# A change to a kernel

A Trainium2 kernel in raw Bass. Each change is traced through the code before it is run; then its result is given, and at the end why.

## The inputs

From the reference program:

~~~python
kernel_name = 'mk_gnn_preln_d4_gnn_r8_5c6352'
~~~

The reference program's inputs, by name, type and shape:

~~~text
x: float32 [3750, 256]
src: int32 [63750]
dst: int32 [63750]
edge_attr_64: float32 [63750, 64]
edge_type_8: int32 [63750]
L0_gnn_conv_weights: float32 [8, 4, 256, 64]
L0_gnn_attn_l: float32 [8, 4, 64]
L0_gnn_attn_r: float32 [8, 4, 64]
L0_gnn_h_bias: float32 [256]
L1_gnn_W: float32 [256, 10]
L1_gnn_bias: float32 [10]
L1_gnn_cluster_emb: float32 [10, 256]
L2_gnn_eps: float32 []
L2_gnn_ee_w1: float32 [64, 256]
L2_gnn_ee_b1: float32 [256]
L2_gnn_ee_w2: float32 [256, 256]
L2_gnn_ee_b2: float32 [256]
L2_gnn_w1: float32 [256, 1024]
L2_gnn_b1: float32 [1024]
L2_gnn_g1: float32 [1024]
L2_gnn_be1: float32 [1024]
L2_gnn_w2: float32 [1024, 1024]
L2_gnn_b2: float32 [1024]
L2_gnn_g2: float32 [1024]
L2_gnn_be2: float32 [1024]
L2_gnn_w3: float32 [1024, 256]
L2_gnn_b3: float32 [256]
L2_gnn_bn_g: float32 [256]
L2_gnn_bn_b: float32 [256]
L3_gnn_gamma: float32 [256]
L3_gnn_beta: float32 [256]
L3_gnn_W_l: float32 [256, 256]
L3_gnn_b_l: float32 [256]
L3_gnn_W_r: float32 [256, 256]
~~~

## The kernel

This version passes the check below. Parts that the changes do not touch are left out, as marked.

~~~python
from contextlib import ExitStack
import concourse.bass as bass
from concourse import mybir
P = 128
F32 = mybir.dt.float32
BF16 = mybir.dt.bfloat16
I32 = mybir.dt.int32
ALU = mybir.AluOpType
ACT = mybir.ActivationFunctionType
AX = mybir.AxisListType.X
DVE = mybir.EngineType.DVE
PE = mybir.EngineType.PE
# ... lines 13 to 26 left out
def gnn(nc, x, src, dst, edge_attr, edge_type, conv_w, attn_l, attn_r, h_bias, gcn_w, gcn_b, cluster,
        eps, ee_w1, ee_b1, ee_w2, ee_b2, w1, b1, g1, be1, w2, b2, g2, be2, w3, b3, bn_g, bn_b,
        gamma, beta, w_l, b_l, w_r, out):
    N, D = x.shape
# ... lines 31 to 37 left out
    NT = -(-N // P)
    NJ = NT // 2
    NTAIL = N - (NT - 1) * P
    NPAD = NT * P
    LB, LT = 4, 125
    T = LB * LT
# ... lines 44 to 47 left out
    AW = NPAD + 40
# ... lines 49 to 55 left out
    feat_d = nc.dram_tensor("feat_d", (NPAD, R * RW), F32).ap()
    h2_d = nc.dram_tensor("h2_d", (NPAD, D), F32).ap()
    AD = 512 + NPAD
# ... lines 59 to 62 left out
    a_d = nc.dram_tensor("a_d", (NPAD, AD), BF16).ap()
    rel_d = nc.dram_tensor("rel_d", (T * P,), BF16).ap()
    key_d = nc.dram_tensor("key_d", (T * P,), F32).ap()
    xb_d = nc.dram_tensor("xb_d", (NPAD, D), F32).ap()
    with ExitStack() as ctx:
# ... lines 68 to 71 left out
        PS = ctx.enter_context(nc.psum_tensor("PS", [P, 8, 512], F32))
        X = sb("X", [P, NT, D])
        SUMS = sb("SUMS", [P, 5, AW])
        SL = sb("SL", [P, 10, D])
        OHB = sb("OHB", [P, 1280])
        AL = sb("AL", [P, 2048])
        BG = sb("BG", [P, 15872])
# ... lines 79 to 88 left out
        EW2 = sb("EW2", [P, 2, D])
# ... lines 90 to 99 left out
        COL = sb("COL", [P, 16])
# ... lines 101 to 103 left out
        QC = sb("QC", [LT, 4, LB])
        QI = sb("QI", [LT, 2, LB], I32)
        ONES = sb("ONES", [P, P])
        ACC, HS = SUMS[:, 0:3, :], SUMS[:, 3:5, :]
        AG = SUMS[:, 1:3, :]
        DEG = SUMS[:, 0, :]
        B2C, B1C, CSUM, CB2, SC2 = COL[:, 0:2], COL[:, 2:4], COL[:, 4:6], COL[:, 6:8], COL[:, 8:9]
        ACF = ACC.rearrange("p a n -> p (a n)")
        HSF = HS.rearrange("p a n -> p (a n)")
# ... lines 113 to 144 left out
        DEN = OHB[:, 0:NT * (H + 1)].rearrange("p (t c) -> p t c", t=NT)
        RDN = OHB[:, 1024:1024 + NT * H].rearrange("p (t h) -> p t h", h=H)
# ... lines 147 to 156 left out
        BROW = OHB[0:1, 320:320 + T]
        RING = BG[:, 0:3 * NB * RW].rearrange("p (i k n) -> p i k n", i=3, k=NB)
        HT = BG[:, 0:2 * NPAD].rearrange("p (c n) -> p c n", c=2)
        SA = BG[:, 2 * NPAD:15872]
        RB = [v.bitcast(BF16).rearrange("p (h e) -> p h e", h=2) for v in (SA[:, 6144:6784], SA[:, 7296:7936])]
        QR = SA[0:1, 6784:6784 + T].bitcast(I32)
        TMP = OHB[:, 0:10 * RH].rearrange("p (h n) -> p h n", h=2)
# ... lines 164 to 170 left out
        OH = OHB[:, :].rearrange("p (k n) -> p k n", k=10)
        OHBF = OHB[:, :].bitcast(BF16).rearrange("p (k n two) -> p k n two", k=10, two=2)
        EA = [XF[:, 3688 + 256 * i:3944 + 256 * i].rearrange("p (k n) -> p k n", k=4) for i in range(3)]
        EAT = [XF[0:ED + 1, 4456 + 512 * i:4968 + 512 * i].rearrange("p (k n) -> p k n", k=4) for i in range(2)]
        HM = [XF[:, 5480 + 1024 * i:6504 + 1024 * i].rearrange("p (k n) -> p k n", k=4) for i in range(2)]
        FIRST = BG[0:LT, 3584:3584 + LB * NPAD // 2].bitcast(BF16).rearrange("p (b n) -> p b n", b=LB)
        OWN, OWNR = (BG[0:LT, 11264 + LB * K * i:11264 + LB * K * (i + 1)].rearrange("p (b k) -> p b k", b=LB)
                     for i in range(2))
        OWN3 = BG[0:LT, 11344:11344 + LB * K3 // 2].bitcast(BF16).rearrange("p (b a k) -> p b a k", b=LB, a=3)
        TILE0 = BG[0:LT, 11404:11404 + NT]
        ZOWN = BG[:, 11464:11464 + NT * K].rearrange("p (t k) -> p t k", k=K)
        YS = BG[:, 12300:12300 + NT * K3 // 2].bitcast(BF16).rearrange("p (t a k) -> p t a k", a=3, k=K)
        Y = BG[:, 12800:12800 + NT * K].rearrange("p (t k) -> p t k", k=K)
        Z = BG[:, 13100:13100 + NT * K].rearrange("p (t k) -> p t k", k=K)
        ZM = BG[:, 13400:13400 + NT]
        W1S = BG[:, 0:2048].rearrange("p (c n) -> p c n", c=2)
        BR = [BG[:, 2048:3072], BG[:, 3072:4096]]
        B3R, GNR, BNR = (BG[:, 4096 + D * i:4096 + D * (i + 1)] for i in range(3))
        W2S = BG[:, 4864:13056].rearrange("p (c n) -> p c n", c=KH)
        W3S = BG[:, 13056:15104].rearrange("p (c n) -> p c n", c=KH)
# ... lines 191 to 197 stand in the diff
        BLR = AG[:, 1, 2048:2304]
        GMR, BTR = BG[:, 15104:15360], OHB[:, 1024:1280]
        HR = SLF[:, 2048:2560].rearrange("p (i n) -> p i n", i=2)
        PART = [HS[:, 0, 0:NPAD].bitcast(BF16), HS[:, 1, 0:NPAD].bitcast(BF16), AG[:, 0, 0:NPAD].bitcast(BF16)]
        ZRO = SA[:, 0:AD // 4].bitcast(BF16)
        KEY0, TCOL, MULT0 = SA[:, 1088:1088 + T], SA[:, 4688:4688 + T], SA[:, 5188:5188 + T]
        KEYR = SLF[:, 0:2 * CT * P].rearrange("p (i k n) -> p i k n", i=2, k=CT)
        SAME0 = SLF[:, 2 * CT * P:5 * CT * P // 2].bitcast(BF16).rearrange("p (k n) -> p k n", k=CT)
        IDENTB = IOTA[:, 0:P // 2].bitcast(BF16)
        SG = BG[:, 0:2 * NPAD].rearrange("p (c n) -> p c n", c=2)
        VB = OHB[:, 0:1024].rearrange("p (c n) -> p c n", c=2)
        VBK = OHB[0:K3, 0:512]
        REST = OHB[:, :].rearrange("p (t n) -> p t n", t=5)
        SPLIT3 = BG[:, 2048:13568].bitcast(BF16).rearrange("p (t a n) -> p t a n", t=NT, a=3)
        def slots(*places):
            return [v[:, o:o + 512].bitcast(BF16) for v, o in places]
        AR = [slots(*((BG, 512 * k) for k in range(7))),
              slots(*((AL, 512 * k) for k in range(4)), *((BG, 13568 + 512 * k) for k in range(3))),
              slots(*((SUMS[:, 2, :], 2304 + 512 * k) for k in range(2)), *((AL, 512 * k) for k in range(4)),
                    (SUMS[:, 2, :], 3328))]
# ... lines 218 to 220 left out
        def s(name):
            if name not in S:
                S[name] = sem(name)
            return S[name]
# ... lines 225 to 240 left out
        EDGE_TURN, EDGE_HIDDEN = PS[:, 6, 0:2 * P], PS[:, 6, :]
# ... lines 242 to 252 left out
        def mine(eng, ins, name, value):
            ins.then_inc(s(name), 1)
            eng.wait_ge(s(name), value)
        def pairs(eng, step=None, per=0):
# ... lines 257 to 277 left out
        def rows(d, t):
            return d[bass.ds(t * P, P), :]
        block = ctx.enter_context(nc.Block())
        @block.sync
        def _(sp):
# ... lines 283 to 287 left out
            for a, t in ((dst, DI), (src, SI), (edge_type, TI)):
                v = t.rearrange("t (b e) -> t b e", b=LB)
                load(v[:, 0:LB - 1, :], a[0:(LB - 1) * LT * P].rearrange("(b t e) -> t b e", b=LB - 1, e=P), "edges_in")
                n = EFULL - (LB - 1) * LT
                load(v[0:n, LB - 1, :], a[(LB - 1) * LT * P:EFULL * P].rearrange("(t e) -> t e", e=P), "edges_in")
                load(v[n:n + 1, LB - 1, 0:ETAIL], a[EFULL * P:E].rearrange("(o e) -> o e", o=1), "edges_in")
# ... lines 294 to 308 left out
            with nc.allow_non_contiguous_dma(reason="small weight columns"):
                load(W1A[0:ED, :], ee_w1, "small_in")
                load(W1A[ED:ED + 1, :], ee_b1.rearrange("(o n) -> o n", o=1), "small_in")
                load(EW2[:, :, :], ee_w2.rearrange("(c p) n -> p c n", p=P), "small_in")
# ... lines 313 to 315 left out
                load(B2C, ee_b2.rearrange("(c p) -> p c", p=P), "small_in")
# ... lines 317 to 323 left out
            load(rel_d.rearrange("(b t e) -> t b e", b=LB, e=P), RELQ.rearrange("t (b e) -> t b e", b=LB), "rel_out")
            load(key_d.rearrange("(b t e) -> t b e", b=LB, e=P), KEYT.rearrange("t (b e) -> t b e", b=LB), "key_out")
# ... lines 326 to 329 left out
            with sp.Fori(0, IT // 2) as w:
                for b in range(2):
                    u = 2 * w + b
                    for h in range(2):
                        sp.wait_ge(s("oht_ready"), 2 * u + h + 1)
                        load(RB[b][:, h, :], rel_d[bass.ds((10 * u + 5 * h) * P, 5 * P)].partition_broadcast(P),
                             f"rows{b}_in{h}")
                    sp.wait_ge(s("val_ready"), u + 1)
                    load(KEYR[:, b, :, :].rearrange("p k n -> p (k n)"),
                         key_d[bass.ds(CT * u * P, CT * P)].partition_broadcast(P), f"rows{b}_in1")
# ... lines 340 to 371 left out
            load(W1S, w1.rearrange("(c p) n -> p c n", p=P), "mlp_in")
# ... lines 373 to 418 left out
        def _(pool):
# ... lines 420 to 444 left out
            def scatter(t):
                pool.indirect_dma_start(
                    a_d.rearrange("n (w o) -> (n w) o", o=1), bass.IndirectOffsetOnAxis(ap=IDXS[:, t:t + 1], axis=0),
                    VAL[:, t:t + 1], None,
                ).then_inc(a_set[t % 4], 16)
            def gather(t):
                if t >= 3 * NB:
                    pool.wait_ge(s("agg_ps"), t - 3 * NB + 1 + 20)
                pool.indirect_dma_start(
                    RING[:, t // NB % 3, t % NB, :], None, feat_d.rearrange("n (r d) -> (n r) d", r=R),
                    bass.IndirectOffsetOnAxis(ap=IDXST[:, t:t + 1], axis=0),
# ... lines 456 to 483 left out
        def _(act):
# ... lines 485 to 500 left out
            for t in range(NT):
# ... lines 502 to 504 left out
                act.activation(STAGE[:, i, :, D:RW], ELS[:, t, :].rearrange("p (r h) -> p r h", r=R),
                               ACT.Copy).then_inc(s("tab_el"), 1)
                for q in range(4):
                    act.wait_ge(s("tab_ps"), 4 * t + q + 1)
                    act.activation(STAGE[:, i, 2 * q:2 * q + 2, 0:D], PS[:, 4 + q, :].rearrange("p (r n) -> p r n", r=2),
                                   ACT.Copy).then_inc(s("tab_free"), 1)
# ... lines 511 to 516 left out
            act.activation(SUMS[:, :, :].rearrange("p a n -> p (a n)"), bc(EPSC[:, 0:1], [P, 5 * AW]), ACT.Copy,
# ... lines 518 to 521 left out
            def soft_take(b):
                act.wait_ge(s("ex_ps"), b + 1)
                act.activation(EXT[:, b % 2, :, 1:H + 1].rearrange("p k h -> p h k"),
                               PS_EX.rearrange("p (h k) -> p h k", h=H), ACT.Copy).then_inc(s("ex_sb"), 1)
            def edge_turned(v):
# ... lines 527 to 529 left out
                turned = EDGE_TURN.rearrange("p (k n) -> p k n", k=2)
                act.activation(EAT[v % 2][0:ED, 0::2, :], turned[0:ED, :, :], ACT.Copy).then_inc(s("ea_t"), 1)
                act.activation(EAT[v % 2][0:ED, 1::2, :], turned[ED:2 * ED, :, :], ACT.Copy).then_inc(s("ea_t"), 1)
# ... lines 533 to 546 left out
            for b in range(NS):
                act.wait_ge(s("ex_sb"), b + 1)
                for k in range(NB):
# ... lines 550 to 552 left out
                    for q in range(H):
                        m = RING[:, b % 3, k, q * DH:(q + 1) * DH]
                        last = act.activation(m, m, ACT.Copy, scale=EXT[:, b % 2, k, 1 + q:2 + q])
# ... lines 556 to 564 left out
            def row_in(t):
                act.wait_ge(s("n1_tp"), t + 1)
                act.activation(HT1[:, t, :, :], PS_ROW1[t % 2].rearrange("p (c n) -> p c n", c=2),
                               ACT.Copy).then_inc(s("n1_ht"), 1)
            act.wait_ge(s("dve_mark"), DVE_MARKS["dg_in"])
            act.activation(DG[:, :], DG[:, :], ACT.Sqrt, bias=1.0).then_inc(s("dg_sqrt"), 1)
            for g in range(NG):
                v = slice(GT * g, GT * (g + 1))
                act.wait_ge(s("norm_stats"), g + 2)
                act.activation(RS[:, v], MV[:, v, 1], ACT.Sqrt, bias=EPSC[:, 0:1]).then_inc(s("norm_sqrt"), 1)
                act.wait_ge(s("norm_scale"), g + 2)
                for t in range(GT * g, GT * (g + 1)):
                    if t >= 10:
                        act.wait_ge(s("n1_used"), t - 9)
                        act.wait_ge(s("n1_tp"), t - 9)
                    norm_row(1, t)
                    if t >= GT * g + 2:
                        row_in(t - 2)
                for t in range(GT * (g + 1) - 2, GT * (g + 1)):
                    row_in(t)
# ... lines 585 to 591 stand in the diff
            for q in range(-(-NT // 4)):
                n = min(4, NT - 4 * q)
                act.wait_ge(s("g1_tp"), q + 1)
                act.activation(STRS[q // 5][:, (q % 5) * 4 * P:((q % 5) * 4 + n) * P], PS[0:K, q % 4, 0:n * P],
                               ACT.Copy).then_inc(s("g1_st"), 1)
            def split_cast(out, in_, name, n):
                act.wait_ge(s(name), n)
                act.activation(out, in_, ACT.Copy).then_inc(s("split"), 1)
            rstd(NG + 1)
            for q in range(NT // 5):
                v = slice(5 * q, 5 * q + 5)
                for t in range(5 * q, 5 * q + 5):
                    if t >= 10:
                        act.wait_ge(s("n2_tp"), t - 9)
                        if t % 5 == 0:
                            act.wait_ge(s(f"h2_out{q % 2}"), 16 * (q // 2))
# ... lines 608 to 633 left out
            def rows_first(p):
                act.wait_ge(s("l3_d"), 7 * p + 2)
                for i in range(2):
                    xt = X[:, bass.ds(2 * p + i, 1), :].rearrange("p a d -> p (a d)")
# ... lines 638 to 645 left out
            def rows_part(p, a):
                act.wait_ge(s("l3_d"), 7 * p + 5 + a)
                act.activation(PART[a][:, bass.ds(2 * p * D, 2 * D)], HR[:, :, :].rearrange("p i n -> p (i n)"),
                               ACT.Copy).then_inc(s("l3_a"), 1)
# ... lines 650 to 654 left out
            def dense_pair(j, more, behind):
# ... lines 656 to 667 left out
                if more:
# ... lines 669 to 671 left out
                if more:
# ... lines 673 to 681 left out
            for w in range(2):
                act.activation(WLR[:, w, :, :].rearrange("p c n -> p (c n)"), PS[:, 6 + w, :], ACT.Copy).then_inc(s("w3_sb"), 1)
# ... lines 684 to 686 left out
            def self_columns(t):
# ... lines 688 to 690 left out
                act.activation(HTR[:, t % 2, :, :].rearrange("p c n -> p (c n)"), PS[:, t % 2, 0:D],
                               ACT.Copy).then_inc(s("n3_ht"), 1)
# ... lines 693 to 695 left out
        def _(pe):
# ... lines 697 to 701 left out
            for bank, a in enumerate((RELF, SF, STF, TF)):
                for b in range(LB):
                    last = turn(PS[:, bank, b * LT:(b + 1) * LT], a[:, b * P:(b + 1) * P], LT)
            for bank, q in ((4, 0), (5, 2)):
                for b in range(LB):
                    last = turn(PS[0:1, bank, b * LT:(b + 1) * LT], QC[:, q, b:b + 1], LT)
            for bank, e in ((6, 0), (7, P - 1)):
                for b in range(LB):
# ... lines 710 to 741 left out
            def er_half(u, h, qs):
                pe.wait_ge(s("oht_ready"), 2 * u + h + 5)
                pe.wait_ge(s("er_done"), 2 * u + h + 1)
                for k in range(5):
                    o = PS[:, h, k * 3 * RH:(k + 1) * 3 * RH]
                    q = qs[5 * h + k]
                    pe.matmul(o, OHT[:, h, 0, k * P:(k + 1) * P], ERB[:, bass.ds(q, 3 * RH)], start=True, stop=False)
                    last = pe.matmul(o, OHT[:, h, 1, k * P:(k + 1) * P], ERB[:, bass.ds(q + 3 * RH, 3 * RH)],
# ... lines 750 to 752 left out
            pe.matmul(PS[:, 3, 0:T], ONES[0:1, :], BROW, start=True, stop=True).then_inc(s("pe_mark"), 1)
# ... lines 754 to 780 left out
            def soft_back(b):
# ... lines 782 to 784 left out
                pe.matmul(PS_RESC[:, 0:1], IDENT[0:1, :], ONES[0:1, 0:1], start=False, stop=True)
# ... lines 786 to 864 left out
            def weight_sums():
                pe.wait_ge(s("added"), T + 10)
                for t in range(NT):
                    last = turn(PS_DEN[:, H3 * t:H3 * (t + 1)], SUMS[0:H3, 0, t * P:(t + 1) * P], H3)
                last.then_inc(s("pe_mark"), 1)
            def sums_turn(t):
                if t >= 2:
                    pe.wait_ge(s("f0_done"), t - 1)
                for c in range(2):
                    last = turn(PS_SUMS1[t % 2][:, c * P:(c + 1) * P], SUMS[:, c + 1, t * P:(t + 1) * P], P)
# ... lines 875 to 885 left out
                    last = pe.matmul(PS_LOGIT[:, t * K:(t + 1) * K], HT1[:, t, c, :], GW[:, c, :],
                                     start=(c == 0), stop=(c == 1))
                return last
            weight_sums()
            pe.wait_ge(s("b1_relu"), 1)
            for f in range(2):
                for c in range(2):
                    pe.matmul(PS_CB2[:, f:f + 1], EW2[:, c, f * P:(f + 1) * P], B1C[:, c:c + 1],
                              start=(c == 0), stop=(c == 1))
            for i in range(NT + HOME_LAG + 2):
                if i < NT:
                    sums_turn(i)
                if 0 <= i - HOME_LAG < NT:
                    row_turn(i - HOME_LAG)
                if 0 <= i - HOME_LAG - 2 < NT:
# ... lines 901 to 920 stand in the diff
                for t in range(NT):
                    rhs = adjacency_here(pe, 0, g, t)
                    for o in range(0, w, 512):
                        m = min(512, w - o)
# ... lines 925 to 932 stand in the diff
                        for b in range(LB):
                            pe.matmul(PS[:, 6 + t // 15, t % 15 * K3:(t % 15 + 1) * K3], FIRST[:, b, t * P:(t + 1) * P],
                                      OWN3[:, b, :, :].rearrange("p a k -> p (a k)"), start=(b == 0), stop=(b == LB - 1))
                while g >= 2 and (turned + 1) * P <= GROUPS[g - 1][0] - 512:
                    cluster_turn(turned)
                    turned += 1
            pe.wait_ge(s("d_free"), len(GROUPS))
            for t in range(turned, NT):
                last = cluster_turn(t)
            last.then_inc(s("pe_mark"), 1)
            NQ = -(-NT // 4)
            pe.wait_ge(s("dve_mark"), DVE_MARKS["z_soft"])
            for q in range(NQ + 1):
                if q < NQ:
                    if q >= 4:
# ... lines 948 to 955 left out
                            pe.wait_ge(s("g1_done"), t - 3)
                        pe.matmul(PS[:, 4 + t % 4, 0:D], STRS[t // 20][:, (t % 20) * P:(t % 20 + 1) * P], CE[:, :],
                                  start=True, stop=True).then_inc(s("g1_mm"), 1)
            def h2_part(t, part):
                return SPLIT3[:, t, part, :]
            for t in range(5):
                turn_ring(2, t)
            for g in range(len(GROUPS)):
                if g == 1:
                    pe.wait_ge(s("n2_ht"), NT)
                for t in range(NT):
                    if g == 0 and t % 5 == 0:
                        pe.wait_ge(s("split"), 3 * (t // 5) + 3)
                    adjacent(1, g, t, h2_part)
                    if g == 0 and t + 5 < NT:
# ... lines 971 to 982 stand in the diff
                    for c in range(kc):
                        last = pe.matmul(PS[:, to + q, 0:width], lhs[:, i, c, :], w[:, c, q * width:(q + 1) * width],
# ... lines 985 to 992 stand in the diff
                if q == 1:
                    last.then_inc(s(f"m_ps{i}"), 1)
            def dense3(i, j):
                pe.wait_ge(s(f"m_h{i}"), 2 * j + 2)
                pe.wait_ge(s("mlp_in"), 32)
                dense(i, H1T, W3S, [0], D, 4 + 2 * i).then_inc(s(f"m_y{i}"), 1)
            def turn_hidden(i, j, l):
                pe.wait_ge(s(f"m_z{i}"), 2 * j + l + 1)
                if l == 0:
                    pe.wait_ge(s(f"m_out{i}"), j + 1)
                for c in range(KH):
                    last = turn(PS[:, 4 + 2 * i + c // 4, (c % 4) * P:(c % 4 + 1) * P], ZR[:, i, c * P:(c + 1) * P], P)
                last.then_inc(s(f"m_t{i}"), 1)
            def dense_pair(j, more):
                dense1(1, j)
                dense2(0, j, 0)
                turn_hidden(1, j, 0)
# ... lines 1010 to 1029 stand in the diff
            with pe.Fori(0, NJ - 1) as j:
                dense_pair(j, True)
            dense_pair(NJ - 1, False)
            pe.wait_ge(s("l3_in"), 16 * 3)
            for w in range(2):
                pe.wait_ge(s("m_out1"), NJ + 1)
                for c in range(2):
                    for o in range(2):
                        last = turn(PS[:, 6 + w, (2 * c + o) * P:(2 * c + o + 1) * P], WRAW[:, w, o, c * P:(c + 1) * P], P)
            last.then_inc(s("pe_mark"), 1)
            def self_turn(t):
                if t >= 2:
                    pe.wait_ge(s("n3_ht"), t - 1)
                for c in range(2):
                    for a in range(3):
                        last = pe.matmul(PS[:, t % 2, c * P:(c + 1) * P], PART[a][:, t * D + c * P:t * D + (c + 1) * P],
# ... lines 1046 to 1087 left out
        def _(dve):
            step = Steps(dve, s("dve_steps"))
            tt, ts, stt, cp = dve.tensor_tensor, dve.tensor_scalar, dve.scalar_tensor_tensor, dve.tensor_copy
# ... lines 1091 to 1095 left out
            step(dve.memset(ONES[:, :], 1.0))
            dve.wait_ge(s("edges_in"), 16 * 9)
            v3 = lambda a: a.rearrange("t (b e) -> t b e", b=LB)
            step(cp(DF, DI))
            step(cp(SF, SI))
            step(cp(TF, TI))
            step(stt(out=STF, in0=SF, scalar=float(R), in1=TF, op0=ALU.mult, op1=ALU.add))
            step(ts(QC[:, 0, :], v3(DF)[:, :, 0], float(N), None, ALU.min))
            step(cp(QI[:, 0, :], QC[:, 0, :]))
            step(ts(QI[:, 1, :], QI[:, 0, :], 7, 7, ALU.logical_shift_right, ALU.logical_shift_left))
            step(cp(QC[:, 1, :], QI[:, 1, :]))
            step(ts(QC[:, 2, :], QC[:, 1, :], 3.0 * RH / P, None, ALU.mult))
            step(tt(v3(RELF), v3(DF), bc(QC[:, 0, :].unsqueeze(2), [LT, LB, P]), ALU.subtract))
            step(stt(out=KEYT, in0=SF, scalar=4096.0, in1=RELF, op0=ALU.mult, op1=ALU.add))
            tt(v3(RELQ), v3(DF), bc(QC[:, 1, :].unsqueeze(2), [LT, LB, P]), ALU.subtract).then_inc(s("dve_mark"), 1)
# ... lines 1111 to 1113 left out
            cp(IDXST[:, :], PS[:, 2, 0:T]).then_inc(s("idx_ready"), 1)
            cp(IDXS[:, :], PS[:, 1, 0:T]).then_inc(s("idx_ready"), 1)
            step(cp(DREL[:, 0:T], PS[:, 0, 0:T]))
            step(cp(DREL[:, T:T + 5], PS[:, 0, 0:5]))
            step(cp(BASE[:, :], PS[0:1, 4, 0:T]))
            step(cp(QR, PS[0:1, 5, 0:T]))
            mine(dve, tt(TM, bc(PS[:, 3, 0:T].unsqueeze(2), [P, T, R]), bc(IOTA[:, 0:R].unsqueeze(1), [P, T, R]),
                         ALU.is_equal), "prep_used", 1)
            b20 = lambda a: a.rearrange("o (b k) -> o b k", k=NB)
            step(cp(LR[:, 0:T], PS[0:1, 7, 0:T]))
# ... lines 1124 to 1126 left out
            for row, first, to in ((KFR, 0, 1), (KBR, 1, 0)):
                step(tt(KR[:, 0:T], WR[:, 0:T], JR[:, first:first + T], ALU.mult))
                step(dve.memset(row, -BIG))
                step(ts(row[:, :, to:to + NB], b20(KR[:, 0:T]), BIG, -BIG, ALU.mult, ALU.add))
            step(ts(JNR[:, :, 0:NB], b20(JR[:, 0:T]), BIG, -BIG, ALU.mult, ALU.add))
            step(ts(JNR[:, :, NB], b20(JR[:, 1:T + 1])[:, :, NB - 1], BIG, -BIG, ALU.mult, ALU.add))
# ... lines 1133 to 1146 left out
            def norm_scaled(l):
                dve.wait_ge(s("norm_sqrt"), l + 1)
                step(dve.reciprocal(RS[:, :], RS[:, :]))
                stt(out=NBI[:, :], in0=MV[:, :, 0], scalar=-1.0, in1=RS[:, :], op0=ALU.mult, op1=ALU.mult)\
# ... lines 1151 to 1156 left out
            for c in range(2):
                for a in range(2):
                    step(tt(HT[:, 0, 0:R * D], WALL[:, c, :], ATT[:, a, :], ALU.mult))
# ... lines 1160 to 1163 left out
            cp(CSR, bc(CSUM.unsqueeze(2), [P, 2, P])).then_inc(s("dve_mark"), 1)
            def take_turned(l, t):
                dve.wait_ge(s(f"n{l}_tp"), t + 1)
                cp(HT[:, :, t * P:(t + 1) * P], PS[:, t % 4, 0:D].rearrange("p (c n) -> p c n", c=2))\
# ... lines 1168 to 1172 left out
            for q in range(4):
# ... lines 1174 to 1176 left out
                cp(ELS[:, 8 * q:8 * q + n, :], v[:, :, 0, :]).then_inc(s("elr_done"), 1)
                cp(ER.rearrange("p (t r) -> p t r", r=RH)[:, 8 * q:8 * q + n, :], v[:, :, 1, :])\
# ... lines 1179 to 1181 left out
            cp(CW[:, :], PS[:, 6, 0:K]).then_inc(s("tab_free"), 4)
# ... lines 1183 to 1185 left out
            for a in range(3):
                step(cp(er3[:, 0:NT, a, :], er1))
# ... lines 1188 to 1190 left out
            cp(BROW, BASE[:, :]).then_inc(s("dve_mark"), 1)
            step(stt(out=KEY0, in0=IDXS[:, :], scalar=4096.0, in1=DREL[:, 0:T], op0=ALU.mult, op1=ALU.add))
# ... lines 1193 to 1197 left out
            step(stt(out=TCOL, in0=DREL[:, 0:T], scalar=0.0, in1=TCOL, op0=ALU.is_equal, op1=ALU.mult))
            step(tt(MULT0, MULT0, TCOL, ALU.add))
            step(stt(out=IDXS[:, :], in0=IDXS[:, :], scalar=float(AD), in1=MULT0, op0=ALU.mult, op1=ALU.add))
# ... lines 1201 to 1203 left out
            def dst_one_hot(u, h, b, v):
                dve.wait_ge(s(f"rows{b}_in{h}"), 16 * (1 + h) * (v + 1))
                ts(OHT[:, h, 0, :], RB[b][:, h, :], IOTP[:, 0:1], None, ALU.is_equal)
                mine(dve, ts(OHT[:, h, 1, :], RB[b][:, h, :], IOTP[:, 1:2], None, ALU.is_equal), "oht_ready", 2 * u + h + 5)
            def counts(u, b):
                for k in range(CT):
                    n = bass.ds(CT * u + k, 1)
# ... lines 1211 to 1213 left out
            def values(u):
                v = bass.ds(CT * u, CT)
                cp(VAL[:, v], MULT0[:, v]).then_inc(s("val_ready"), 1)
            def er_step(u, following=None):
                for h in range(2):
                    dve.wait_ge(s("er_ps"), 2 * u + h + 1)
                    mine(dve, dve.tensor_reduce(
# ... lines 1221 to 1226 left out
                step(tt(tm.rearrange("p (k h) -> p k h", h=H), tm.rearrange("p (k h) -> p k h", h=H),
                        bc(TM[:, bass.ds(10 * u, 10), :].rearrange("p k r -> p (k r)").unsqueeze(2), [P, 10 * R, H]),
                        ALU.mult))
                step(dve.tensor_reduce(AL[:, bass.ds(10 * u * H, 10 * H)].rearrange("p (k h) -> p k h", h=H),
# ... lines 1231 to 1249 left out
            cp(KEY, KEY0).then_inc(s("dve_mark"), 1)
            for to, row in ((FOLLOWS, KFR), (FOLLOWED, KBR), (JOINS, JNR)):
                step(cp(to, row))
# ... lines 1253 to 1257 left out
            ts(CONT, CONT, BIG, -BIG, ALU.mult, ALU.add).then_inc(s("cont_ready"), 1)
# ... lines 1259 to 1265 left out
            def soft_in(b):
# ... lines 1267 to 1269 left out
                stt(out=ET, in0=ET, scalar=0.2, in1=ET, op0=ALU.mult, op1=ALU.max).then_inc(s("e_in"), 1)
                step(cp(h3(KF4), bc(FOLLOWS[:, b:b + 1, :], [1, H, NB + 1])))
                step(cp(h3(KB4), bc(FOLLOWED[:, b:b + 1, :], [1, H, NB + 1])))
# ... lines 1273 to 1280 left out
            def soft_rows(b):
                dve.wait_ge(s("ends_ps"), b + 1)
                if b > 0:
                    step(cp(h3(PS_LAST)[:, :, 0:1], h3(SFR)[:, :, NB:NB + 1]))
# ... lines 1285 to 1297 left out
            def gat_one_hot(n):
                k = slice(5 * (n % 2), 5 * (n % 2) + 5)
                mine(dve, tt(OH[:, k, :], bc(IOTA[:, :].unsqueeze(1), [P, 5, P]),
                             bc(DREL[:, 5 * n:5 * n + 5].unsqueeze(2), [P, 5, P]), ALU.is_equal), "oh_ready", n + 1)
            def soft_split(b):
                dve.wait_ge(s("ex_sb"), b + 1)
                parts = EXB[b % 2][:, 0:NB * H3].rearrange("p (k a c) -> p k a c", k=NB, a=3)
                step(cp(parts[:, :, 0, :], EXT[:, b % 2, :, :]))
                step(tt(EXR, EXT[:, b % 2, :, :], parts[:, :, 0, :], ALU.subtract))
                step(cp(parts[:, :, 1, :], EXR))
                step(tt(EXR, EXR, parts[:, :, 1, :], ALU.subtract))
                cp(parts[:, :, 2, :], EXR).then_inc(s("ex_split"), 1)
# ... lines 1310 to 1317 left out
            for b in range(NS):
# ... lines 1319 to 1321 left out
                for k in range(NB):
# ... lines 1323 to 1325 left out
                    if b > 0 and k == 0:
                        dve.wait_ge(s("ex_ps"), b + 1)
                        dve.wait_ge(s("added"), n + 10)
                        c = SUMS[:, 0:3, bass.ds(base[0], 1)]
                        step(tt(c, c, PS_RESC.unsqueeze(2), ALU.mult))
                        if SOON + CB * (b - 1) < TR:
                            v = slice(SOON + CB * (b - 1), min(SOON + CB * b, T))
                            cp(VAL[:, v], MULT[:, v]).then_inc(s("val_batch"), 1)
# ... lines 1334 to 1336 left out
                    a = SUMS[:, :, bass.ds(base[k], P)]
# ... lines 1338 to 1355 left out
            def first_one_hot(b, q):
                return stt(out=FIRST[:, b, 5 * q * P:5 * (q + 1) * P].rearrange("p (t n) -> p t n", t=5),
                    in0=bc(IOTA[0:LT, :].unsqueeze(1), [LT, 5, P]), scalar=QC[:, 0, b:b + 1],
                    in1=bc(TILE0[:, 5 * q:5 * q + 5].unsqueeze(2), [LT, 5, P]), op0=ALU.subtract, op1=ALU.is_equal)
            def attention_weights():
# ... lines 1361 to 1363 left out
                cp(DG[:, :], DEN[:, :, 0]).then_inc(s("dve_mark"), 1)
                step(dve.reciprocal(RDN, RDN))
            def attention_out(t):
                dve.wait_ge(s("f0_tp"), t + 1)
                for h in range(H):
                    o = slice(h * DH, (h + 1) * DH)
                    last = stt(out=X[:, t, o], in0=PS_SUMS1[t % 2][:, o], scalar=RDN[:, t, h:h + 1], in1=X[:, t, o],
                               op0=ALU.mult, op1=ALU.add)
# ... lines 1372 to 1378 left out
            def group_scale(g):
# ... lines 1380 to 1382 left out
                stt(out=NBI[:, v], in0=MV[:, v, 0], scalar=-1.0, in1=RS[:, v], op0=ALU.mult, op1=ALU.mult)\
# ... lines 1384 to 1387 left out
            def home():
                step(ts(TILE0, IOTA[0:LT, 0:NT], -float(P), None, ALU.mult))
# ... lines 1390 to 1399 left out
                        group_scale(t // GT - 1)
                    if t >= HOME_LAG:
                        row_add(t - HOME_LAG)
                for t in range(NT - HOME_LAG, NT - GT):
                    row_add(t)
                group_scale(NG - 1)
                dve.wait_ge(s("dg_sqrt"), 1)
                step(dve.reciprocal(DG[:, :], DG[:, :]))
                for t in range(NT - GT, NT):
                    row_add(t)
                logits_out()
            def logits_out():
                dve.wait_ge(s("pe_mark"), PE_MARKS["n1_ps"])
                step(tt(Y, PS_LOGIT.rearrange("p (t k) -> p t k", k=K), bc(CW[:, :].unsqueeze(1), [P, NT, K]), ALU.add))
                tt(Y, Y, bc(DG[:, :].unsqueeze(2), [P, NT, K]), ALU.mult).then_inc(s("dve_mark"), 1)
# ... lines 1415 to 1420 stand in the diff
                    v = PS[0:K3, 2 * (g % 2):2 * (g % 2) + 2, :].rearrange("p a n -> p (a n)")
                    if g == 0:
                        step(cp(VBK, v[:, 0:512]))
                    o = 512 if g == 0 else 0
                    cp(ACC[0:K3, 1, c0 + o - 512:c0 + w - 512], v[:, o:w]).then_inc(s("d_free"), 1)
                    if g == 1:
                        dve.wait_ge(s("pe_mark"), PE_MARKS["own_tp"])
                        step(dve.tensor_reduce(OWN, PS[0:LT, 7, 0:LB * K3].rearrange("p (b a k) -> p b k a", b=LB, a=3),
                                               AX, ALU.add))
                        for a in range(3):
                            step(cp(OWN3[:, :, a, :], OWNR if a else OWN))
                            if a < 2:
                                step(tt(OWNR, OWNR if a else OWN, OWN3[:, :, a, :], ALU.subtract))
                        dve.engine_nop().then_inc(s("dve_mark"), 1)
            def neighbours(p, into, held, banks, ahead=None, beside=None):
                for g, (c0, w) in enumerate(GROUPS):
# ... lines 1437 to 1440 left out
                    if g == 0:
                        step(cp(held, v[:, :, 0:512]))
                    o = 512 if g == 0 else 0
                    a = into[:, :, c0 + o - 512:c0 + w - 512]
                    step(tt(a, a, v[:, :, o:w], ALU.add))
                    dve.engine_nop().then_inc(s("d_free"), 1)
                    for n in range(GR * g, min(GR * (g + 1), TR)):
                        if beside and g == 0 and n % 5 == 0 and n // 5 < NT:
                            beside(n // 5)
                        if n % 10 == 0:
                            base = bases(n, 10)
                        a = into[:, :, bass.ds(base[n % 10], 1)]
                        step(tt(a, a, held[:, :, n:n + 1], ALU.add))
            def sum_banks(g):
                return PS[:, 4 * (g % 2):4 * (g % 2) + 4, :].rearrange("p (c a) n -> p c (a n)", c=2)
            home()
            for a in range(3):
                step(cp(YS[:, :, a, :], Y if a == 0 else Z))
# ... lines 1459 to 1467 stand in the diff
                for z, bank in ((Z, 4), (ZOWN, 6)):
                    step(dve.tensor_reduce(z[:, 15 * i:15 * i + 15, :],
                                           PS[:, bank + i, 0:15 * K3].rearrange("p (t a k) -> p t k a", t=15, a=3), AX,
                                           ALU.add))
            step(tt(Z, Z, ZOWN, ALU.add))
            step(tt(Z, Z, Y, ALU.add))
            step(tt(Z, Z, bc(DG[:, :].unsqueeze(2), [P, NT, K]), ALU.mult))
            step(tt(Z, Z, bc(GB[:, :].unsqueeze(1), [P, NT, K]), ALU.add))
            step(dve.tensor_reduce(ZM, Z, AX, ALU.max))
            tt(Z, Z, bc(ZM.unsqueeze(2), [P, NT, K]), ALU.subtract).then_inc(s("dve_mark"), 1)
            dve.wait_ge(s("z_exp"), 1)
            step(dve.tensor_reduce(ZM, Z, AX, ALU.add))
            step(dve.reciprocal(ZM, ZM))
            tt(Z, Z, bc(ZM.unsqueeze(2), [P, NT, K]), ALU.mult).then_inc(s("dve_mark"), 1)
            for t in range(NT + 1):
# ... lines 1483 to 1488 left out
            step(last)
            row_means()
            norm_scale(NG + 1)
            def split_rest(k, part, rows_in, high):
                dve.wait_ge(s("split"), 3 * k + part)
                mine(dve, tt(REST, rows_in if part == 1 else REST, high, ALU.subtract), "rest", 2 * k + part)
            for q in range(NT // 5):
                k = 5 * q % 10
                split_rest(q, 1, SL[:, k:k + 5, :], SPLIT3[:, 5 * q:5 * q + 5, 0, :])
                for t in range(5 * q, 5 * q + 5):
                    if t % 5 == 2:
                        split_rest(q, 2, None, SPLIT3[:, 5 * q:5 * q + 5, 1, :])
                    dve.wait_ge(s("n2_tp"), t + 1)
                    for c in range(2):
                        last = ts(AG[:, c, t * P:(t + 1) * P], PS[:, 4 + t % 4, c * P:(c + 1) * P], SC2, CB2[:, c:c + 1],
# ... lines 1504 to 1512 stand in the diff
            cp(IDENTB, IDENT[:, :])
            dve.wait_ge(s("mlp_bias"), 16 * 7)
            for i in range(2):
                dve.sem_inc(s(f"m_out{i}"), 1)
                dve.sem_inc(s(f"h2r_free{i}"), 1)
            def scalars(m, i, name, n):
                dve.wait_ge(s(name), n)
# ... lines 1520 to 1529 stand in the diff
                step(tt(ZR[:, i, :], PS[:, 2 * i:2 * i + 2, :].rearrange("p a n -> p (a n)"), BR[l], ALU.add))
                dve.nop(nofuse=True)
                dve.bn_stats(STAT[:, i, 0:6], ZR[:, i, 0:512])
                step(dve.bn_stats(STAT[:, i, 6:12], ZR[:, i, 512:1024]))
                dve.nop(nofuse=True)
                mine(dve, dve.bn_aggr(SM[:, i, 0:2], STAT[:, i, 0:12]), f"m_var{i}", n)
                mine(dve, scalars(SM, i, f"m_sqrt{i}", n), f"m_scale{i}", n)
            def dense_out(i, j):
                dve.wait_ge(s(f"m_y{i}"), j + 1)
                dve.wait_ge(s(f"h2r_in{i}"), 16 * (j + 1))
                yr = HTR[:, i, :, :].rearrange("p c n -> p (c n)")
                mine(dve, tt(yr, PS[:, 4 + 2 * i, 0:D], B3R, ALU.add), f"m_out{i}", j + 2)
                mine(dve, tt(yr, yr, H2R[:, i, :], ALU.add), f"h2r_free{i}", j + 2)
                dve.nop(nofuse=True)
                step(dve.bn_stats(STAT[:, i, 0:6], yr))
                dve.nop(nofuse=True)
                mine(dve, dve.bn_aggr(YM[:, i, 0:2], STAT[:, i, 0:6]), f"y_var{i}", j + 1)
                step(scalars(YM, i, f"y_sqrt{i}", j + 1))
                step(ts(yr, yr, YM[:, i, 3:4], YM[:, i, 4:5], ALU.mult, ALU.add))
                step(tt(yr, yr, GNR, ALU.mult))
                step(tt(yr, yr, BNR, ALU.add))
                xt = X[:, bass.ds(2 * j + i, 1), :].rearrange("p a d -> p (a d)")
                step(stt(out=xt, in0=yr, scalar=0.0, in1=xt, op0=ALU.max, op1=ALU.add))
            def mean_factor(j):
                a = SUMS[:, 0:1, bass.ds(2 * j * P, 2 * P)]
# ... lines 1555 to 1557 left out
            def rows_stats(p, l):
                if l:
                    dve.wait_ge(s("l3_a"), 7 * p + 2)
                for i in range(2):
                    of = HR[:, i, :] if l else X[:, bass.ds(2 * p + i, 1), :].rearrange("p a d -> p (a d)")
# ... lines 1563 to 1569 left out
            def rows_scale(p, l):
# ... lines 1571 to 1574 left out
                stt(out=NBI[:, v], in0=MV[:, v, 0], scalar=-1.0, in1=RS[:, v], op0=ALU.mult, op1=ALU.mult)\
                    .then_inc(s("l3_d"), 1)
            def rows_affine(p):
                dve.wait_ge(s("l3_a"), 7 * p + 4)
                step(tt(HR, HR, bc(GMR.unsqueeze(1), [P, 2, D]), ALU.mult))
                step(tt(HR, HR, bc(BTR.unsqueeze(1), [P, 2, D]), ALU.add))
                ts(HR, HR, 0.0, None, ALU.max).then_inc(s("l3_d"), 1)
            def rows_rest(p, a):
                dve.wait_ge(s("l3_a"), 7 * p + 5 + a)
                h = HR[:, :, :].rearrange("p i n -> p (i n)")
                tt(h, h, PART[a][:, bass.ds(2 * p * D, 2 * D)], ALU.subtract).then_inc(s("l3_d"), 1)
            def rows_norms(p):
                rows_stats(p, 0)
                rows_scale(p, 0)
                rows_stats(p, 1)
                rows_scale(p, 1)
            def dense_pair(j, more, behind):
                hidden_stats(1, j, 0)
                mean_factor(j)
                if behind:
                    rows_norms(j - 1)
                hidden_stats(0, j, 1)
# ... lines 1597 to 1614 stand in the diff
                step.enter(w, 4 * 3 + 2 * 7 + 2 + 6)
                dense_pair(w + 1, True, True)
                step.leave(NJ - 2)
            dense_pair(NJ - 1, False, True)
            rows_norms(NJ - 1)
            rows_affine(NJ - 1)
            for a in range(2):
                rows_rest(NJ - 1, a)
            dve.wait_ge(s("l3_in"), 16 * 3)
            step(tt(X[:, :, :], X[:, :, :], bc(BLR.unsqueeze(1), [P, NT, D]), ALU.add))
            dve.wait_ge(s("acc_zero"), 2)
            def self_add(t):
                dve.wait_ge(s("n3_ps"), t + 1)
                tt(X[:, t, :], X[:, t, :], PS[:, 2 + t % 2, 0:D], ALU.add).then_inc(s("n3_done"), 1)
            def mean_of(q):
                v = slice(5 * q * P, 5 * (q + 1) * P)
                tt(SG[:, :, v], SG[:, :, v], bc(SUMS[:, 0:1, v], [P, 2, 5 * P]), ALU.mult).then_inc(s("o_mean"), 1)
# ... lines 1632 to 1664 left out
~~~

## The check

Each version is built for the chip and then run in the instruction-level simulator with its race detector on. The run must end, and the outputs must be finite and agree with the reference within bounds. A version can fail by a data race, a semaphore race, a deadlock, NaN or inf, wrong values, a read of memory that it has not written, or a refusal by the build. The simulator fills memory that was never written with NaN and refuses most reads of bytes that still belong to an earlier tile.

## Change 1, to the kernel above

~~~diff
--- before.py
+++ after.py
@@ -191,7 +191,6 @@
         STRS = [SLF[0:K, 0:20 * P], BG[0:K, 10240:10240 + 10 * P]]
         ZR = AL[:, :].rearrange("p (i n) -> p i n", i=2)
         H1T = SLF[:, 0:2048].rearrange("p (i c n) -> p i c n", i=2, c=KH)
-        HIN = OHB[:, 0:512].rearrange("p (i c n) -> p i c n", i=2, c=2)
         H2R = OHB[:, 512:1024].rearrange("p (i n) -> p i n", i=2)
         WRAW = AG[:, 1, 0:1024].rearrange("p (w o n) -> p w o n", w=2, o=2)
         WLR = AG[:, 1, 1024:2048].rearrange("p (w c n) -> p w c n", w=2, c=2)
@@ -585,7 +584,7 @@
             for c in range(8):
                 act.wait_ge(s("deg_ps"), c + 1)
                 n = min(512, AW - 512 * c)
-                act.activation(DEG[:, 512 * c:512 * c + n], PS[:, 4 + c % 4, 0:n], ACT.Copy).then_inc(s("deg_sb"), 1)
+                act.activation(DEG[:, 512 * c:512 * c + n], PS[:, 4 + c % 2, 0:n], ACT.Copy).then_inc(s("deg_sb"), 1)
             act.wait_ge(s("dve_mark"), DVE_MARKS["z_shift"])
             act.activation(Z, Z, ACT.Exp).then_inc(s("z_exp"), 1)
             act.wait_ge(s("dve_mark"), DVE_MARKS["z_soft"])
@@ -901,20 +900,29 @@
                     last = row_logits(i - HOME_LAG - 2)
             last.then_inc(s("pe_mark"), 1)
             def spread_counts(c):
-                if c >= 4:
-                    pe.wait_ge(s("deg_sb"), c - 3)
+                if c >= 2:
+                    pe.wait_ge(s("deg_sb"), c - 1)
                 n = min(512, AW - 512 * c)
-                pe.matmul(PS[:, 4 + c % 4, 0:n], ONES[0:1, :], SUMS[0:1, 0, 512 * c:512 * c + n],
+                pe.matmul(PS[:, 4 + c % 2, 0:n], ONES[0:1, :], SUMS[0:1, 0, 512 * c:512 * c + n],
                           start=True, stop=True).then_inc(s("deg_ps"), 1)
+            def edge_part(e):
+                if e >= 2:
+                    pe.wait_ge(s("ee_home"), e - 1)
+                for f in range(2):
+                    for c in range(2):
+                        last = pe.matmul(PS[:, 6 + e % 2, f * P:(f + 1) * P], EW2[:, c, f * P:(f + 1) * P],
+                                         HS[:, c, e * P:(e + 1) * P], start=(c == 0), stop=(c == 1))
+                last.then_inc(s("ee_ps"), 1)
             def cluster_turn(t):
                 return turn(PS[:, 4 + t // 15, t % 15 * K3:(t % 15 + 1) * K3], ACC[0:K3, 1, t * P:(t + 1) * P], K3)
             pe.wait_ge(s("ys_ready"), 1)
-            turned = 0
+            turned = edges_home = 0
             for g, (c0, w) in enumerate(GROUPS):
                 if g >= 2:
                     pe.wait_ge(s("d_free"), g - 1)
                 if g == 2:
                     pe.wait_ge(s("deg_sb"), 8)
+                    pe.wait_ge(s("ee_home"), NT)
                     for b in range(LB):
                         last = turn(PS[0:LT, 7, b * K3:(b + 1) * K3], VBK[:, b * LT:(b + 1) * LT], K3)
                     last.then_inc(s("pe_mark"), 1)
@@ -925,8 +933,11 @@
                         last = pe.matmul(PS[0:K3, 2 * (g % 2) + o // 512, 0:m], YS[:, t, :, :].rearrange("p a k -> p (a k)"),
                                          rhs[:, o:o + m], start=(t == 0), stop=(t == NT - 1))
                     last.then_inc(s("a_used"), 1)
-                    if g < 2 and t % 7 == 6:
-                        spread_counts(4 * g + t // 7)
+                    if g == 0 and t % 3 == 0 and t // 3 < 8:
+                        spread_counts(t // 3)
+                    if edges_home < NT and (g * NT + t - 4) * NT >= edges_home * 54:
+                        edge_part(edges_home)
+                        edges_home += 1
                 if g == 2:
                     pe.wait_ge(s("dve_mark"), DVE_MARKS["own_ready"])
                     for t in range(NT):
@@ -971,12 +982,6 @@
                         turn_ring(2, t + 5)
             pe.wait_ge(s("mlp_in"), 16)
             pe.wait_ge(s("d_free"), 2 * len(GROUPS))
-            def edge_part(i, j):
-                for f in range(2):
-                    for c in range(2):
-                        last = pe.matmul(PS[:, 2 * i, f * P:(f + 1) * P], EW2[:, c, f * P:(f + 1) * P],
-                                         HS[:, c, bass.ds((2 * j + i) * P, P)], start=(c == 0), stop=(c == 1))
-                last.then_inc(s(f"m_ee{i}"), 1)
             def dense(i, lhs, w, banks, width, to):
                 kc = w.shape[1]
                 for q in banks:
@@ -985,8 +990,11 @@
                                          start=(c == 0), stop=(c == kc - 1))
                 return last
             def dense1(i, j):
-                pe.wait_ge(s(f"m_hin{i}"), j + 1)
-                dense(i, HIN, W1S, range(2), 512, 2 * i).then_inc(s(f"m_ps{i}"), 1)
+                for q in range(2):
+                    for c in range(2):
+                        last = pe.matmul(PS[:, 2 * i + q, :], AG[:, c, bass.ds((2 * j + i) * P, P)],
+                                         W1S[:, c, q * 512:(q + 1) * 512], start=(c == 0), stop=(c == 1))
+                last.then_inc(s(f"m_ps{i}"), 1)
             def dense2(i, j, q):
                 pe.wait_ge(s(f"m_h{i}"), 2 * j + 1)
                 last = dense(i, H1T, W2S, [q], 512, 2 * i)
@@ -1010,20 +1018,16 @@
                 dense2(0, j, 1)
                 dense2(1, j, 0)
                 turn_hidden(0, j, 1)
+                dense2(1, j, 1)
                 if more:
                     pe.wait_ge(s("m_var0"), 2 * j + 2)
-                    edge_part(0, j + 1)
-                dense2(1, j, 1)
-                if more:
                     dense1(0, j + 1)
                 dense3(0, j)
                 turn_hidden(1, j, 1)
                 if more:
-                    edge_part(1, j + 1)
                     turn_hidden(0, j + 1, 0)
                 dense3(1, j)
-            edge_part(0, 0)
-            edge_part(1, 0)
+            pe.wait_ge(s("m_out1"), 1)
             dense1(0, 0)
             turn_hidden(0, 0, 0)
             pe.wait_ge(s("mlp_late"), 16 * KH)
@@ -1415,6 +1419,13 @@
                 dve.wait_ge(s("dve_mark"), DVE_MARKS["y_ready"])
                 step(tt(CB2, PS_CB2, B2C, ALU.add))
                 step(ts(SC2, SC2, 2.0, None, ALU.add))
+            def edge_home(e):
+                dve.wait_ge(s("deg_sb"), e // 4 + 1)
+                dve.wait_ge(s("ee_ps"), e + 1)
+                for c in range(2):
+                    last = stt(out=HS[:, c, e * P:(e + 1) * P], in0=DEG[:, e * P:(e + 1) * P], scalar=B2C[:, c:c + 1],
+                               in1=PS[:, 6 + e % 2, c * P:(c + 1) * P], op0=ALU.mult, op1=ALU.add)
+                last.then_inc(s("ee_home"), 1)
             def cluster_sums():
                 for g, (c0, w) in enumerate(GROUPS):
                     dve.wait_ge(s("a_used"), adj(0, g, NT - 1) + 1)
@@ -1459,9 +1470,13 @@
                 if a < 2:
                     step(tt(Z, Y if a == 0 else Z, YS[:, :, a, :], ALU.subtract))
             dve.engine_nop().then_inc(s("ys_ready"), 1)
-            for i in range(6 * LB):
-                last = first_one_hot(i // 6, i % 6)
-            step(last)
+            for e in range(NT):
+                edge_home(e)
+                if e < 6 * LB:
+                    last = first_one_hot(e // 6, e % 6)
+                if e == 6 * LB - 1:
+                    step(last)
+            dve.wait_ge(s("ee_home"), NT)
             cluster_sums()
             dve.wait_ge(s("pe_mark"), PE_MARKS["f1_tp"])
             for i in range(2):
@@ -1504,9 +1519,7 @@
                                   ALU.mult, ALU.add)
                     last.then_inc(s("n2_ht"), 1)
             dve.wait_ge(s("n2_ht"), NT)
-            for c in range(2):
-                step(stt(out=AG[:, c, 0:NPAD], in0=DEG[:, 0:NPAD], scalar=B2C[:, c:c + 1], in1=AG[:, c, 0:NPAD],
-                         op0=ALU.mult, op1=ALU.add))
+            step(tt(AG[:, :, 0:NPAD], AG[:, :, 0:NPAD], HS[:, :, 0:NPAD], ALU.add))
             step(dve.memset(AG[:, :, NPAD:AW], 0.0))
             dve.wait_ge(s("split"), 3 * NT // 5)
             neighbours(1, AG, VB, sum_banks)
@@ -1520,10 +1533,6 @@
                 step(dve.reciprocal(m[:, i, 3:4], m[:, i, 2:3]))
                 return stt(out=m[:, i, 4:5], in0=m[:, i, 0:1], scalar=-1.0, in1=m[:, i, 3:4],
                            op0=ALU.mult, op1=ALU.mult)
-            def dense_in(i, j):
-                dve.wait_ge(s(f"m_ee{i}"), j + 1)
-                mine(dve, tt(HIN[:, i, :, :], AG[:, :, bass.ds((2 * j + i) * P, P)],
-                             PS[:, 2 * i, 0:D].rearrange("p (c n) -> p c n", c=2), ALU.add), f"m_hin{i}", j + 1)
             def hidden_stats(i, j, l):
                 n = 2 * j + l + 1
                 dve.wait_ge(s(f"m_ps{i}"), n)
@@ -1597,18 +1606,13 @@
                 if behind:
                     rows_affine(j - 1)
                     rows_rest(j - 1, 0)
-                if more:
-                    dense_in(0, j + 1)
                 if behind:
                     rows_rest(j - 1, 1)
                 hidden_stats(1, j, 1)
                 if more:
                     hidden_stats(0, j + 1, 0)
-                    dense_in(1, j + 1)
                 dense_out(0, j)
                 dense_out(1, j)
-            for i in range(2):
-                dense_in(i, 0)
             hidden_stats(0, 0, 0)
             dense_pair(0, True, False)
             with dve.Fori(0, NJ - 2) as w:
~~~

### Trace

1. Hunks in order.
 - `HIN` (OHB 0:512) is dropped.
 - ACT reads counts from `PS[:, 4 + c % 2]` instead of `4 + c % 4`.
 - PE: `spread_counts` uses banks 4 and 5. A new `edge_part(e)` writes banks 6 and 7 and uses `ee_ps`/`ee_home`. The g==2 wait is extended, and the loop placement is new.
 - The old `edge_part(i, j)` and `m_ee` are removed.
 - `dense1` takes `AG` as its stationary operand, and `m_hin` is removed.
 - `dense_pair` is reordered, with a start wait on `m_out1`.
 - DVE: `edge_home` overwrites `HS`, and the `first_one_hot` loop is merged into it.
 - `AG += HS` replaces `AG += DEG*B2C`, and `dense_in` is removed.

2. Counts. `t // 15` and `q // 5` with 6 groups of 5 tiles give NT = 30, NPAD = 3840, AW = 3880. Spread c runs at g=0, t=3c: t = 0, 3, ..., 21, so all eight are issued. c=0 uses bank 4 and c=1 bank 5. c=2 reuses bank 4 after `deg_sb >= 1`, and c=7 reuses bank 5 after `deg_sb >= 6`, that is, after chunk 5 was copied. ACT reads the same `4 + c % 2`. ACT's overwrite of DEG partition 0 follows `deg_ps`, after the matmul read it. This closes.

3. Are banks 4 to 7 free at t=0, now that the first write is earlier? The writes follow `pe.wait_ge(s("ys_ready"), 1)`. That increment follows `home()`, where `logits_out` consumes `PS_LOGIT` and the `CB2` step consumes `PS_CB2`. Those logits needed the row columns ACT had copied out, and the attention sums were consumed earlier in `home()`. The old code relied on the same semaphore for banks 4 to 7, and its argument holds at t=0 as well.

4. Edge schedule: condition `(n - 4) * 30 >= 54e` with n = 30g + t. e=0 falls at n=4, e=1 at n=6, e=15 at n=31, e=29 at n=57 (52.2 rounded up plus 4). All 30 are issued before g==2, at most one per trip. So the g==2 wait on `ee_home >= 30` has all its producers ahead of it.

5. Can edge parts and homes wait on each other? PE at e waits `ee_home >= e-1`, which is home(e-2). That needs `ee_ps >= e-1`, already issued, and `deg_sb >= (e-2)//4 + 1`. For e=29 that is chunk 6, issued at n=18. For e=6 it is chunk 1, issued at n=3, while e=6 goes out at n=15. DVE between homes runs only one-hots, needing nothing from PE. `cluster_sums` now starts after every home, but PE waits on `d_free` only at g >= 2, by which point n=57 has passed. There is no cycle.

6. Data of the homes. PE reads HS block e; DVE writes it after `ee_ps >= e+1`. The next edge part reads another block. Banks 6 and 7 are reused only after home(e-2): the increment sits on the c=1 instruction, and the Trainium skill states VectorE's queue is strict FIFO, so the c=0 read is finished too. The two groups in one bank are sequential and closed, so the second `start` clears bits without losing data. `stt` has one PSUM tensor input (the edge part), `DEG` from SBUF at partition 0 and a pointer scalar. This is legal.

7. Is HS complete that early? PE waited `added >= T + 10` in `weight_sums`, and the adds cover all five rows through `SUMS[:, :, bass.ds(base[k], P)]`. The old code read raw HS in the last phase, so nothing overwrote it in between. B2C and EW2 were likewise still read late. `cluster_sums` writes `ACC[0:K3, 1]`, which is SUMS row 1, not rows 3 and 4.

8. Bank 7 at g==2 (`turn(PS[0:LT, 7, ...])`) and banks 6/7 for the FIRST matmuls follow `ee_home >= NT`. `cluster_turn` in banks 4/5 follows `deg_sb >= 8`. FIRST: all 24 one-hots are issued by e=23, with `step(last)` there, ahead of `own_ready`. This closes.

9. Arithmetic. Old: (AG + DEG*B2C + neighbours) + EW2ᵀHS per tile. New: the same terms, with DEG*B2C + EW2ᵀHS placed in HS and added before the neighbours. Columns are e*P in both. The tt follows `ee_home >= NT`. The sums agree up to rounding.

10. `dense1` reads AG directly. Writers: the tt, the memset and every `neighbours` add are stepped, so they finished before `dve.sem_inc(s(f"m_out{i}"), 1)`. PE waits `m_out1 >= 1`; the next increment (value 2) needs the first pair's output, so the wait has one meaning. No later DVE write touches AG's unread tiles.

11. Does losing `m_hin` free a PSUM bank too early? `dense1(1, j)` overwrites banks 2 and 3, last read by `hidden_stats(1, j-1, 1)`. PE earlier ran `turn_hidden(1, j-1, 1)`, whose `m_z1 >= 2j` comes after that stepped read. `dense1(0, j+1)` keeps `m_var0 >= 2j + 2`, after the read of banks 0 and 1. ZR rewrites wait on `m_ps`, issued after the transposes on PE.

12. Deadlock in the pair: `turn_hidden(0, j+1, 0)` needs `m_out0 >= j+2` from `dense_out(0, j)`. That needs `m_y0` from `dense3(0, j)`, issued before it. `dense_out(1, j)` follows on DVE. `hidden_stats(0, j+1, 0)` needs `dense1(0, j+1)`, also issued before. The `step.enter` count 12 + 14 + 2 + 6 stands, since `dense_in` used `mine`, not `step`.

13. Who overwrites AG or HS in the last phase? PART[0], PART[1] and PART[2] at pair p cover 256 floats, the columns of pair p only. `rows_part(j-1, 2)` follows DVE work behind `m_ps1` of pair j-1, so AG of that pair has been read. WRAW, WLR and BLR cover AG[:, 1, 0:2304], tiles 0 to 17. The wait before the `l3_in` loads is left out. If it follows the last `H2R` load, PE could still be reading only tile 29 at column 3712, which does not overlap. A left-out wait on `m_hin` or `m_ee` would hang, but no printed line shows one.

14. A register offset now sits on the stationary operand: `AG[:, c, bass.ds(...)]`. Printed dynamic PE reads (`ERB`, old `HS`) were moving operands. The Trainium skill states no ban, and fp32 matmul takes its weights itself. This is a small residual risk of refusal.

15. Weighing: no printed line leaves a read unordered. The riskiest new access is PE reading AG in `dense1`, closed by the stepped adds before `m_out1`, with bank reuse closed by `m_z1` and `m_var0`. The in-place HS homes are closed by `ee_ps` and `ee_home`. The unseen load waits and the dynamic stationary operand are what remain. The forecast is a pass.

Verdict before the run: it passes the check (chance of passing: 82 in 100).

### Result

The version was refused by the build.

~~~text
AssertionError: a register-held lhsT / LDWEIGHTS address is not supported with float32 operands
  line 694, in gnn: @block.tensor
  line 1035, in _: dense_pair(j, True)
  line 1015, in dense_pair: dense1(1, j)
  line 995, in dense1: last = pe.matmul(PS[:, 2 * i + q, :], AG[:, c, bass.ds((2 * j + i) * P, P)],
~~~

## Trying a fix

The build refuses a float32 stationary operand whose address is held in a register. Step 14 named this operand only as a small risk. Line 995 passes `AG[:, c, bass.ds((2 * j + i) * P, P)]`, and line 1035 calls `dense_pair` with the `j` of `pe.Fori`, so through line 1015 the offset is in a register. The rewritten `dense1` set it off; `edge_part(e)` and the other printed stationary operands have fixed addresses. A repair can stage each AG tile at a fixed address and order its copy and reads. Copying on DVE into `HIN` does this under the old `m_hin` counts, and the edge term stays in AG. Unrolling the loop would touch every engine's register-driven counts.

~~~diff
--- before.py
+++ after.py
@@ -192,4 +192,5 @@
         ZR = AL[:, :].rearrange("p (i n) -> p i n", i=2)
         H1T = SLF[:, 0:2048].rearrange("p (i c n) -> p i c n", i=2, c=KH)
+        HIN = OHB[:, 0:512].rearrange("p (i c n) -> p i c n", i=2, c=2)
         H2R = OHB[:, 512:1024].rearrange("p (i n) -> p i n", i=2)
         WRAW = AG[:, 1, 0:1024].rearrange("p (w o n) -> p w o n", w=2, o=2)
@@ -991,9 +992,6 @@
                 return last
             def dense1(i, j):
-                for q in range(2):
-                    for c in range(2):
-                        last = pe.matmul(PS[:, 2 * i + q, :], AG[:, c, bass.ds((2 * j + i) * P, P)],
-                                         W1S[:, c, q * 512:(q + 1) * 512], start=(c == 0), stop=(c == 1))
-                last.then_inc(s(f"m_ps{i}"), 1)
+                pe.wait_ge(s(f"m_hin{i}"), j + 1)
+                dense(i, HIN, W1S, range(2), 512, 2 * i).then_inc(s(f"m_ps{i}"), 1)
             def dense2(i, j, q):
                 pe.wait_ge(s(f"m_h{i}"), 2 * j + 1)
@@ -1534,4 +1532,6 @@
                 return stt(out=m[:, i, 4:5], in0=m[:, i, 0:1], scalar=-1.0, in1=m[:, i, 3:4],
                            op0=ALU.mult, op1=ALU.mult)
+            def dense_in(i, j):
+                mine(dve, cp(HIN[:, i, :, :], AG[:, :, bass.ds((2 * j + i) * P, P)]), f"m_hin{i}", j + 1)
             def hidden_stats(i, j, l):
                 n = 2 * j + l + 1
@@ -1607,4 +1607,6 @@
                     rows_affine(j - 1)
                     rows_rest(j - 1, 0)
+                if more:
+                    dense_in(0, j + 1)
                 if behind:
                     rows_rest(j - 1, 1)
@@ -1612,6 +1614,9 @@
                 if more:
                     hidden_stats(0, j + 1, 0)
+                    dense_in(1, j + 1)
                 dense_out(0, j)
                 dense_out(1, j)
+            for i in range(2):
+                dense_in(i, 0)
             hidden_stats(0, 0, 0)
             dense_pair(0, True, False)
~~~

`dense1` again has a fixed address. Each rewrite of `HIN` follows `hidden_stats(i, j, 1)`, whose wait for `m_ps` at 2j + 2 covers the earlier `dense1` reads. The first copies follow the stepped last use of `VB`. DVE issues each copy before it needs that tile's `m_ps`, so no cycle forms, and `mine` leaves the step count alone. The refusal may have hidden an ordering fault in the early edge homes or in left-out lines. Chance of passing: 85 in 100.

The patched version passed the check.

The pass confirms that the refusal is gone and showed no second fault; the patched version was not run on a chip. The patch cures the fault. It gives up the direct read of `AG` and the removal of `HIN` and `m_hin`. The start wait on `m_out1` is now covered by `m_hin`. "Unrolling the loop would touch every engine's register-driven counts" is false: `with pe.Fori(0, NJ - 1) as j` is PE's own loop, so it could be unrolled alone, with every engine's semaphore counts unchanged.

## Why change 1 failed

The builder takes no float32 stationary operand at a register-held address; the rule comes from the refusal itself. At `dense1(0, 0)` the offset is a Python constant, so only the calls inside the loop meet it. Before the change, `HIN[:, i, c, :]` with a Python `i` protected the matmul, and the register offset stood in the moving operand `HS` and in DVE reads of `AG`, where it is accepted.

On a chip. The build refuses this version, so no program exists and nothing reaches a chip.

The trace in hindsight. Step 14 is where the forecast went wrong. It named the exact operand, noted that printed dynamic PE reads "were moving operands", and then closed with "The Trainium skill states no ban" and "a small residual risk of refusal". Absence of a ban was taken as permission.

The printed code gave a warning: the stationary operands of the matmuls inside PE's register-driven loop (`HIN`, `H1T`, `EW2`) have static addresses, and the removed `dense_in` wrote the sum of a register-addressed `AG` tile and the edge part in PSUM into such a buffer.

Step 6 leaned on strict FIFO together with the increment on the c=1 instruction. The patched version leaves the `edge_home` lines as they were and passes.

To carry over. When a change lets a matmul read its tile directly instead of from a staging copy, check whether the new lhsT is float32 with an offset taken from a `Fori` variable; the builder refuses that, although a register-held offset was accepted in the moving operand and in a VectorE copy.
